# A change to a kernel

A Trainium2 kernel in raw Bass. Each change is traced through the code before it is run; then its result is given, and at the end why.

## The inputs

From the reference program:

~~~python
kernel_name = 'mk_flamingo_gated_d2_seqx_r8_19c38b'
~~~

The reference program's inputs, by name, type and shape:

~~~text
x: float32 [8, 128, 512]
ctx_4096: float32 [8, 128, 512]
mask_1x1xSxS2_ff0: float32 [1, 1, 128, 128]
g_xattn: float32 [2]
g_ffn: float32 [2]
L0_xattn_q_proj_w: float32 [4096, 512]
L0_xattn_k_proj_w: float32 [1024, 512]
L0_xattn_v_proj_w: float32 [1024, 512]
L0_xattn_o_proj_w: float32 [512, 4096]
L0_xattn_q_norm_w: float32 [128]
L0_xattn_k_norm_w: float32 [128]
L0_ffn_up: float32 [16, 32, 128]
L0_ffn_down: float32 [16, 128, 32]
L0_ffn_perm: int32 [512]
L1_xattn_Wt: float32 [128, 128]
L1_xattn_Wp: float32 [128, 128]
L1_xattn_Wg: float32 [128, 128]
L1_xattn_Wz: float32 [128, 16]
L1_xattn_gn_w: float32 [128]
L1_xattn_gn_b: float32 [128]
L1_ffn_gate_w: float32 [8, 512]
L1_ffn_gate_b: float32 [8]
L1_ffn_expert_w: float32 [8, 512, 512]
L1_ffn_expert_b: float32 [8, 512]
~~~

## The kernel

This version passes the check below. Parts that the changes do not touch are left out, as marked.

~~~python
from contextlib import ExitStack
import concourse.bass as bass
from concourse.bass import IndirectOffsetOnAxis
from concourse import mybir
F32 = mybir.dt.float32
F32R = mybir.dt.float32r
I32 = mybir.dt.int32
ALU = mybir.AluOpType
ACT = mybir.ActivationFunctionType
LN_EXP_SET = "natural_log_exp_and_others"
AX_X = mybir.AxisListType.X
P = 128
B = 8
HB = B // 2
D = 512
KT = D // P
T = B * P
HG = 4
G = 8
UNITS = G * B
# ... lines 21 to 32 left out
SLOTS = 6
# ... lines 34 to 36 left out
QTOK = 2 * P
HALVES = ((0, HB), (HB, B))
THIRDS = ((0, HB), (HB, HB + 2), (HB + 2, B))
# ... lines 40 to 46 left out
def newton_rsqrt(eng, sem, count, half, seed, tmp, out, three_halves):
# ... lines 48 to 51 left out
    eng.tensor_tensor(tmp, three_halves[:, 0:tmp.shape[1]], tmp, ALU.subtract).then_inc(sem, 1)
# ... lines 53 to 58 left out
def updates_with_stats(dve, s, update, updated, bn_done, mv_done, xval_done, groups):
    for lo, hi in groups:
        for i in range(lo, hi + 2):
            if i < hi:
                update(i).then_inc(updated, 1)
            if lo + 1 <= i <= hi:
                dve.wait_ge(updated, i)
                dve.bn_stats(s.bn[:, i - 1, :], s.x[:, i - 1, :]).then_inc(bn_done, 1)
            if i >= lo + 2:
                dve.wait_ge(bn_done, i - 1)
                dve.bn_aggr(s.mv[:, i - 2, :], s.bn[:, i - 2, :]).then_inc(mv_done, 1)
        layernorm_var(dve, s, mv_done, hi, slice(lo, hi)).then_inc(xval_done, 1)
# ... lines 71 to 73 left out
def layernorm_var(dve, s, step, count, cols):
    dve.wait_ge(step, count)
    return dve.tensor_scalar(s.xval[:, cols], s.mv[:, cols, 1], EPS, 0.5, ALU.add, ALU.mult)
# ... lines 77 to 81 left out
    def sem(self, name):
        self.sems.append(self.nc.alloc_semaphore(name))
        return self.sems[-1]
# ... lines 85 to 87 left out
def project_kv(nc, d, s):
    with ExitStack() as ctx:
# ... lines 90 to 135 left out
        kv_ps = s.ps[0:3]
        kT_ps = s.ps[3:5]
        xT_ps = s.ps[5:7]
# ... lines 139 to 144 left out
        def _(sp):
# ... lines 146 to 149 left out
            for dst, src in ((s.ident[:, :], d.ident), (qw[:, :], d.qw), (kw[:, :], d.kw),
# ... lines 151 to 154 left out
            for dst, src in ((s.up[:, :, :], d.up), (s.down[:, :], d.down), (s.perm_col[:, :], d.perm_col),
                             (s.wt[:, :], d.wt), (s.wzT[:, :], d.wzT), (s.wgT[:, :], d.wgT), (s.wpT[:, :], d.wpT),
                             (s.group_mean[:, :], d.group_mean), (s.gn_w[:, :], d.gn_w), (s.gn_b[:, :], d.gn_b)):
# ... lines 158 to 184 left out
        def _(act):
# ... lines 186 to 192 left out
            act.activation(s.tgates[:, :], s.gates[:, :], ACT.Tanh).then_inc(gates_ready, 1)
# ... lines 194 to 227 left out
        def _(pool):
            pool.memset(s.c15[:, :], 1.5).then_inc(s.c15_set, 1)
            pool.wait_ge(s.c15_set, 1)
            for i in range(NK):
                pool.wait_ge(sumsq_done, i + 1)
                reached(pool, rstd_done, i)
                pool.tensor_scalar(val[:, i % 2, :], ss[:, i % 2, :], 0.5 / P, 0.5 * EPS, ALU.mult, ALU.add)\
# ... lines 235 to 244 left out
        def _(dve):
            dve.memset(s.eps[:, :], EPS).then_inc(s.eps_set, 1)
            def split_w(w, kts):
                for kt in kts:
# ... lines 249 to 256 left out
                    dve.tensor_tensor(w_lo[:, w % 2, kt, :], w_raw[:, w % 2, kt, :],
                                      w_hi[:, w % 2, kt, :].bitcast(F32), ALU.subtract).then_inc(w_lo_done, 1)
            for kt in range(KT):
                split_w(0, [kt])
                dve.wait_ge(ctx_hi_done, kt + 1)
                dve.tensor_tensor(ctx_lo[:, kt, 0:HALF], ctx_raw[:, kt, 0:HALF], ctx_hi[:, kt, 0:HALF].bitcast(F32),
                                  ALU.subtract).then_inc(ctx_lo_done, 1)
            dve.wait_ge(small_ld, 16 * 5)
            dve.tensor_tensor(qkw[:, :], qw[:, :], kw[:, :], ALU.mult).then_inc(qkw_done, 1)
            for kt in range(KT):
                dve.wait_ge(ctx_hi_done, KT + kt + 1)
                dve.tensor_tensor(ctx_lo[:, kt, HALF:T], ctx_raw[:, kt, HALF:T], ctx_hi[:, kt, HALF:T].bitcast(F32),
                                  ALU.subtract).then_inc(ctx_lo_done, 1)
            dve.wait_ge(qkw_done, 1)
            for i in range(NU):
# ... lines 272 to 294 left out
                if i == HB + B:
                    dve.wait_ge(stats_step, 2 * B)
                    dve.tensor_scalar(xval[:, :], mv[:, :, 1], EPS, 0.5, ALU.add, ALU.mult).then_inc(xval_done, 1)
                if XT0 - 1 <= i < XT0 - 1 + B:
# ... lines 299 to 301 left out
                    dve.tensor_scalar(xln[:, n % 2, :], s.x[:, n, :], mv[:, n, 0:1], xrstd[:, n:n + 1],
                                      ALU.subtract, ALU.mult).then_inc(xln_done, 1)
                if XT0 <= i < XT0 + B:
                    n = i - XT0
                    dve.wait_ge(xT_hi_done, n + 1)
                    dve.tensor_tensor(s.xT_lo[:, :, n * P:(n + 1) * P], blocks(xT_ps[n % 2][:, :]),
                                      s.xT_hi[:, :, n * P:(n + 1) * P].bitcast(F32), ALU.subtract)\
                        .then_inc(xT_lo_done, 1)
        @block.tensor
        def _(pe):
            for i in range(NU):
# ... lines 313 to 318 left out
                tok = slice(b * P, (b + 1) * P)
                for kt in range(KT):
# ... lines 321 to 324 left out
                    hi, lo = w_hi[:, w % 2, kt, :], w_lo[:, w % 2, kt, :]
                    pe.matmul(kv_ps[i % 3][:, :], ctx_hi[:, kt, tok], hi, start=(kt == 0), stop=False)
                    pe.matmul(kv_ps[i % 3][:, :], ctx_lo[:, kt, tok], hi, start=False, stop=False)
                    last = pe.matmul(kv_ps[i % 3][:, :], ctx_hi[:, kt, tok], lo, start=False, stop=(kt == KT - 1))
                last.then_inc(kv_done, 1)
                if 2 <= i < NK + 2:
# ... lines 331 to 335 left out
                    for h in range(HG):
                        last = pe.transpose(kT_ps[n % 2][:, h * P:(h + 1) * P], k_sb[:, n % 2, h * P:(h + 1) * P],
                                            s.ident[:, :])
                    last.then_inc(kT_done, 1)
                if XT0 <= i < XT0 + B:
# ... lines 341 to 343 left out
                    for kt in range(KT):
                        last = pe.transpose(xT_ps[n % 2][:, kt * P:(kt + 1) * P], xln[:, n % 2, kt * P:(kt + 1) * P],
                                            s.ident[:, :])
# ... lines 347 to 349 left out
def attention(nc, d, s, block):
    with ExitStack() as ctx:
# ... lines 352 to 392 left out
        ss_done, same_done, picked_done = m.sem("ss_done"), m.sem("same_row_done"), m.sem("ss_picked")
        sumsq_done, ln_done, seed_done = m.sem("q_sumsq"), m.sem("q_ln"), m.sem("q_seeded")
        newton, rstd_done = m.sem("q_newton"), m.sem("q_rstd_done")
        half_done = m.sem("q_half_done")
        qT_copied = m.sem("qT_copied")
        s_done, masked, max_done = m.sem("s_done"), m.sem("masked"), m.sem("max_done")
        exp_done, rsum_done, p_done = m.sem("exp_done"), m.sem("rsum_done"), m.sem("p_done")
        pT_done, pT_hi_done, pT_lo_done = m.sem("pT_done"), m.sem("pT_hi_done"), m.sem("pT_lo_done")
# ... lines 401 to 406 stand in the diff
            return isinstance(g, int) and g == G - 1 and b == last
        q_ps, o_ps = s.ps[0:2], s.ps[2:4]
        ss_ps, s_ps, pT_ps, oT_ps = s.ps[4], s.ps[5], s.ps[6], s.ps[7]
        def run(eng, stages, last_stages):
            def step(g, odd, b):
                last = isinstance(g, int) and 8 * g + b >= UNITS - QAHEAD
                for stage, ahead in last_stages if last else stages:
                    u = 8 * g + b + ahead
                    if not isinstance(u, int) or 0 <= u < UNITS:
# ... lines 416 to 430 left out
        LN2_LAST = {HB - 1: slice(0, HB), HB + 1: slice(HB, HB + 2), B - 1: slice(HB + 2, B)}
        C45 = LN2_LAST[HB + 1]
        def unit_of(b):
            return b // HB, b % HB, slice(b // HB * HALF, (b // HB + 1) * HALF)
        @block.sync
        def _(sp):
# ... lines 437 to 479 left out
            sp.dma_start(s.ctx_nat[:, :, :], d.ctx).then_inc(s.ctx_nat_ld, 16)
        @block.scalar
        def _(act):
            act.wait_ge(qeps_set, 1)
            def oT_split(u, b, g, odd):
                act.wait_ge(pv_done, u + 1)
# ... lines 486 to 502 left out
            def pT_split(u, b, g, odd):
                act.wait_ge(pT_done, u + 1)
                reached(act, pv_done, u)
# ... lines 506 to 522 left out
            def v_split(u, b, g, odd):
                reached(act, v_ld[b // 4], 16 * g)
                reached(act, pv_done, u - 3)
# ... lines 526 to 563 left out
            def copy_z(*bs):
                for n in bs:
# ... lines 566 to 579 left out
        def _(pool):
            def v_split(u, b, g, odd):
                pool.wait_ge(v_hi_done, u + 1)
                pool.tensor_tensor(v_lo[:, b % 4, :], v_raw[:, b, :], v_hi[:, b % 4, :].bitcast(F32), ALU.subtract)\
# ... lines 584 to 588 left out
            def wq_split(kt):
                def stage(u, b, g, odd):
# ... lines 591 to 593 left out
                    pool.tensor_tensor(wq_lo[odd][:, kt, :], wq_raw[:, kt, :], wq_hi[odd][:, kt, :].bitcast(F32),
                                       ALU.subtract).then_inc(wq_lo_done, 1)
                return stage
            def wo_split(h):
                def stage(u, b, g, odd):
# ... lines 599 to 601 left out
                    pool.tensor_tensor(wo_lo[odd][:, h, :], wo_raw[:, h, :], wo_hi[odd][:, h, :].bitcast(F32),
                                       ALU.subtract).then_inc(wo_lo_done, 1)
# ... lines 604 to 614 left out
            def normalise_x(n):
                pool.tensor_scalar(xln2[:, n, :], s.x[:, n, :], mv[:, n, 0:1], s.xrstd[:, n:n + 1],
                                   ALU.subtract, ALU.mult).then_inc(xln_done[0], 1)
# ... lines 618 to 638 left out
        def _(dve):
# ... lines 640 to 643 left out
            dve.wait_ge(s.ones_set, 3)
            dve.tensor_copy(s.ones_r[:, :], s.ones[:, :]).then_inc(s.ones_set, 1)
            for k in range(EXTRA):
                dve.memset(s.steps[:, k:k + 1], float(P * (k + 1))).then_inc(s.ones_set, 1)
            dve.tensor_reduce(same[:, :], s.ident[:, :].rearrange("p (q t) -> p t q", t=ROWS), axis=AX_X, op=ALU.add)\
# ... lines 649 to 654 stand in the diff
                dve.tensor_tensor(oT_lo[:, :], oT_ps[:, :], oT_hi[:, :].bitcast(F32), ALU.subtract)\
                    .then_inc(oT_lo_done, 1)
            def mask_max(u, b, g, odd):
                c, bb, _ = unit_of(b)
                dve.wait_ge(s_done, u + 1)
# ... lines 660 to 662 left out
                for h in range(HG):
                    cols = slice(h * P, (h + 1) * P)
                    last = dve.scalar_tensor_tensor(out=p_sb[:, b % 2, cols], in0=s_ps[:, cols],
                                                    scalar=rstd[:, c, h * HB + bb:h * HB + bb + 1], in1=mask[:, :],
                                                    op0=ALU.mult, op1=ALU.add)
# ... lines 668 to 671 left out
            def pick_sums(u, b, g, odd):
# ... lines 673 to 678 left out
                dve.tensor_tensor(picked[:, :, :], blocks(ss_ps[:, :], HG * HB),
                                  same[:, :].unsqueeze(1).to_broadcast([P, HG * HB, ROWS]), ALU.mult).then_inc(picked_done, 1)
                dve.wait_ge(picked_done, half + 1)
                reached(dve, ln_done, half - 1)
                dve.tensor_reduce(ss[:, c, :], picked[:, :, :], axis=AX_X, op=ALU.add).then_inc(sumsq_done, 1)
            def q_half(u, b, g, odd):
# ... lines 685 to 689 left out
                dve.tensor_scalar(val[:, c, :], ss[:, c, :], 0.5, 0.5 * P * EPS, ALU.mult, ALU.add).then_inc(half_done, 1)
# ... lines 691 to 694 left out
            def pT_split(u, b, g, odd):
                dve.wait_ge(pT_hi_done, u + 1)
                dve.tensor_tensor(pT_lo[:, :], pT_ps[:, :], pT_hi[:, :].bitcast(F32), ALU.subtract)\
                    .then_inc(pT_lo_done, 1)
            def accumulate(u, b, g, odd):
                dve.wait_ge(o_done, u + 1)
                reached(dve, acc_done, u)
                dve.scalar_tensor_tensor(out=s.x[:, b, :], in0=o_ps[b % 2][:, :], scalar=s.tgates[:, 0:1],
                                         in1=s.x[:, b, :], op0=ALU.mult, op1=ALU.add).then_inc(acc_done, 1)
# ... lines 704 to 709 left out
            def split_bias(u, b, g, odd):
                if isinstance(g, int) and g == 0 and b == B - 1:
                    dve.wait_ge(s.exp_b_split, 1)
                    dve.tensor_tensor(s.exp_b_lo[:, :], s.exp_b[:, :], s.exp_b_hi[:, :].bitcast(F32), ALU.subtract)\
# ... lines 714 to 720 left out
            def normalise_ln2(u, b, g, odd):
                if after(u, b, g, HB - 1):
# ... lines 723 to 725 left out
                    for n in (2, 3):
                        dve.tensor_scalar(xln2[:, n, :], s.x[:, n, :], mv[:, n, 0:1], s.xrstd[:, n:n + 1],
                                          ALU.subtract, ALU.mult).then_inc(xln_done[1], 1)
            def normalise_ln2_45(u, b, g, odd):
                if after(u, b, g, HB + 1):
                    dve.wait_ge(xrstd_done, 2)
                    for n in (HB, HB + 1):
                        dve.tensor_scalar(xln2[:, n, :], s.x[:, n, :], mv[:, n, 0:1], s.xrstd[:, n:n + 1],
                                          ALU.subtract, ALU.mult).then_inc(xln_done[1], 1)
# ... lines 735 to 743 left out
        def _(pe):
# ... lines 745 to 754 left out
            def q_proj(u, b, g, odd):
# ... lines 756 to 758 left out
                head = slice(h * P, (h + 1) * P)
                for kt in range(KT):
                    if b == 0 and not (isinstance(g, int) and g == 0):
                        pe.wait_ge(wq_lo_done, 4 * g - 3 + kt)
                    hi, lo = wq_hi[odd][:, kt, head], wq_lo[odd][:, kt, head]
                    xh, xl = s.xT_hi[:, kt, toks], s.xT_lo[:, kt, toks]
                    pe.matmul(q_ps[b % 2][:, :], hi, xh, start=(kt == 0), stop=False)
                    pe.matmul(q_ps[b % 2][:, :], hi, xl, start=False, stop=False)
                    last = pe.matmul(q_ps[b % 2][:, :], lo, xh, start=False, stop=(kt == KT - 1))
                last.then_inc(q_done, 1)
            def sum_squares(u, b, g, odd):
# ... lines 770 to 773 left out
                reached(pe, picked_done, 2 * g + b // HG)
# ... lines 775 to 779 left out
            def p_transpose(u, b, g, odd):
                pe.wait_ge(p_done, u + 1)
                reached(pe, pT_lo_done, u)
                for h in range(HG):
                    last = pe.transpose(pT_ps[:, h * P:(h + 1) * P], p_sb[:, b % 2, h * P:(h + 1) * P],
                                        s.ident[:, :])
# ... lines 786 to 799 left out
            def values(u, b, g, odd):
# ... lines 801 to 807 left out
                pe.matmul(oT_ps[:, :], v_hi[:, b % 4, :], pT_lo[:, :], start=False, stop=True).then_inc(pv_done, 1)
            def transpose_x(u, b, g, odd):
                if after(u, b, g, HB - 1):
                    pe.wait_ge(s.z_copied[1], 1)
                    pe.wait_ge(squared, UNITS)
                    pe.wait_ge(qT_copied, UNITS)
                    pe.wait_ge(picked_done, UNITS // HG)
                    pe.wait_ge(masked, UNITS)
                    for n in range(HB):
                        pe.wait_ge(xln_done[n // 2], n % 2 + 1)
                        for kt in range(KT):
                            last = pe.transpose(xT_ps[n][:, kt * P:(kt + 1) * P], xln2[:, n, kt * P:(kt + 1) * P],
                                                s.ident[:, :])
                        last.then_inc(xT_done, 1)
            def transpose_x45(u, b, g, odd):
                if after(u, b, g, HB + 1):
                    pe.wait_ge(xT_copied[1], 3)
                    pe.wait_ge(xT_copied[0], 1)
                    for n in (HB, HB + 1):
                        pe.wait_ge(xln_done[1], n - 1)
                        for kt in range(KT):
                            last = pe.transpose(xT_ps[n - 2][:, kt * P:(kt + 1) * P], xln2[:, n, kt * P:(kt + 1) * P],
                                                s.ident[:, :])
# ... lines 831 to 833 left out
            def z01(u, b, g, odd):
                if after(u, b, g, B - 2):
                    pe.wait_ge(s.ctx_nat_ld, 16)
                    pe.wait_ge(squared, UNITS)
                    pe.wait_ge(qT_copied, UNITS)
# ... lines 839 to 854 left out
def middle(nc, d, s, block):
    with ExitStack() as ctx:
# ... lines 857 to 860 left out
        xT, yU, xg, yT = s.xT2, s.yU, s.xg, s.yT
# ... lines 862 to 864 left out
        dev = m.sb("dev", [P, B])
# ... lines 866 to 869 left out
        newton, xrstd_done = s.xnewton2, s.xrstd2_done
        xln_done, xT_done, xT_copied = s.xln2_done, s.xT2_done, s.xT2_copied
        ctx_nat_ld = s.ctx_nat_ld
        xT_stored = [m.sem(f"xT2_stored{c}") for c in range(3)]
        gathered = [m.sem(f"xg_gathered{n}") for n in range(3 * KT)]
# ... lines 875 to 881 stand in the diff
        dev_step, gvar_done, gvar_copied = m.sem("dev_step"), m.sem("gvar_done"), m.sem("gvar_copied")
        col_step = m.sem("col_step")
        y_done, x_done, xval3_done = m.sem("y_done"), m.sem("x2_done"), m.sem("xval3_done")
        bn_done, mv_done = m.sem("bn3_done"), m.sem("mv3_done")
        xln3_ln, xseed3_done, xrstd3_done = m.sem("xln3_ln"), m.sem("xseed3_done"), m.sem("xrstd3_done")
        newton4, negm_done = m.sem("newton_y"), m.sem("neg_mean3_done")
        newton3, xshift3_done, xln3_done = m.sem("newton3"), m.sem("xshift3_done"), m.sem("xln3_done")
# ... lines 889 to 891 left out
        res_done, ctx_scaled, centred = m.sem("res_done"), m.sem("ctx_scaled"), m.sem("centred")
        s.res_done, s.centred, s.row_done, s.p_done, s.att_done = res_done, centred, row_done, p_done, att_done
        s.g_copied3, s.yrstd_done, s.xln3_done = g_copied, yrstd_done, xln3_done
        xT_ps, z_ps = {6: s.ps[0], 7: s.ps[1]}, {4: s.ps[6], 5: s.ps[7], 6: s.ps[2], 7: s.ps[3]}
        up_ps = [s.pairs[i] for i in (3, 2, 1)]
        yT_ps, g_ps = s.ps[0:2], s.ps[6:8]
        y_ps, p_ps, sm_ps = [s.ps[i] for i in (0, 2, 3)], [s.ps[i] for i in (4, 5, 0, 2)], s.ps[1]
# ... lines 899 to 904 stand in the diff
            q, jt = divmod(k - KT, KT)
            return jt, slice(HALF + q * QTOK, HALF + (q + 1) * QTOK)
        def hidden(k, j):
            if k < KT:
                return hid[:, 4 * (k % 2) + 2 * j:4 * (k % 2) + 2 * j + 2, :]
            return hid[:, 2 * (k % 4):2 * (k % 4) + 2, :].rearrange("p a (c n) -> p (a c) n", n=QTOK)[:, 2 * j:2 * j + 2, :]
# ... lines 911 to 913 left out
        def _(sp):
            for pair in range(HB):
                c = (0, 0, 1, 2)[pair]
                by_act, by_dve = ((2, 0), (3, 1), (4, 2), (0, 4))[pair]
                reached(sp, xT_copied[1], by_act)
                reached(sp, xT_copied[0], by_dve)
                lo = THIRDS[c][0] * P
# ... lines 921 to 930 stand in the diff
            for e in (4, 5, 0, 1, 2, 3):
                sp.dma_start(s.exp_w[:, e, :, :], d.exp_w[e]).then_inc(s.exp_ld[e // 2], 16)
        @block.scalar
        def _(act):
            def copy_z(b):
# ... lines 936 to 944 left out
            def copy_g(b):
                act.wait_ge(g_done, b + 1)
                act.activation(s.g[:, b, :], g_ps[b % 2][:, :], ACT.Copy).then_inc(g_copied, 1)
            def seed3(c):
                cols = slice(*THIRDS[c])
                act.wait_ge(mv_done, THIRDS[c][1])
                reached(act, xrstd3_done, c)
# ... lines 952 to 960 stand in the diff
            act.preload_act_table(ACT.Gelu)
            for k in range(PACKS):
                toks = pack(k)[1]
                if k < 2:
                    act.wait_ge(xT_done, HB + 2 + 2 * k)
                reached(act, down_done, hidden_free(k))
                for j in range(2):
                    act.wait_ge(up_done, 4 * k + 2 * j + 2)
                    act.activation(hidden(k, j), up_ps[(2 * k + j) % 3][:, :, 0:toks.stop - toks.start], ACT.Gelu)\
# ... lines 970 to 992 stand in the diff
            act.activation(yseed[:, :], yln[:, :], ACT.Exp, scale=-0.5).then_inc(yseed_done, 1)
        @block.gpsimd
        def _(pool):
            def scale_ctx(bs):
                for b in bs:
                    pool.tensor_scalar(ctx_res[:, b, :], s.ctx_nat[:, b, :], s.tgates[:, 1:2], s.tb[:, 0:1],
                                       ALU.mult, ALU.add).then_inc(ctx_scaled, 1)
            def scatter(c, jt):
                lo, hi = THIRDS[c]
                pool.wait_ge(yT_copied, c * KT + jt + 1)
                pool.indirect_dma_start(out=d.yT_scr[c],
                                        out_offset=IndirectOffsetOnAxis(ap=s.perm_col[:, jt:jt + 1], axis=0),
                                        in_=yT[:, jt, lo * P:hi * P], in_offset=None).then_inc(scattered[c], 16)
            def rstd3(c):
                cols = slice(*THIRDS[c])
                pool.wait_ge(xseed3_done, c + 1)
                pool.wait_ge(xval3_done, c + 1)
# ... lines 1010 to 1013 left out
                pool.tensor_tensor(xshift[:, cols], negm[:, cols], xrstd[:, cols], ALU.mult).then_inc(xshift3_done, 1)
            def add_ctx(*bs):
                for b in bs:
                    pool.wait_ge(ctx_scaled, b + 1)
                    pool.wait_ge(x_done, b + 1)
                    pool.tensor_tensor(ctx_res[:, b, :], s.x[:, b, :], ctx_res[:, b, :], ALU.add).then_inc(res_done, 1)
            def gather(c):
                lo, hi = THIRDS[c]
                pool.wait_ge(xT_stored[c], 16 * (hi - lo) // 2)
                for jt in range(KT):
                    pool.indirect_dma_start(out=xg[:, jt, lo * P:hi * P], out_offset=None, in_=d.xT_scr[c],
# ... lines 1025 to 1039 stand in the diff
                scatter(1, jt)
            for jt in range(KT):
                scatter(2, jt)
            add_ctx(0, 1)
# ... lines 1044 to 1052 stand in the diff
                dve.wait_ge(z_done, b + 1)
                dve.tensor_copy(s.z[:, b, :], z_ps[b][:, :]).then_inc(z_copied[0], 1)
            def normalise2(b):
                dve.tensor_scalar(xln2[:, b, :], s.x[:, b, :], mv[:, b, 0:1], xrstd[:, b:b + 1],
                                  ALU.subtract, ALU.mult).then_inc(xln_done[1], 1)
            def copy_xT(b):
                dve.wait_ge(xT_done, b + 1)
                dve.tensor_copy(xT[:, :, b * P:(b + 1) * P], blocks(xT_ps[b][:, :])).then_inc(xT_copied[0], 1)
            def z_stats(b):
                dve.wait_ge(z_copied[0], 1) if b == B - 1 else dve.wait_ge(z_copied[1], b + 1)
# ... lines 1063 to 1070 stand in the diff
            dve.wait_ge(xrstd_done, 3)
            normalise2(6)
            normalise2(7)
            copy_z(7)
            copy_xT(6)
            copy_xT(7)
            z_stats(0)
            for k in range(PACKS):
                jt, toks = pack(k)
                dve.wait_ge(down_done, k + 1)
                dve.tensor_copy(yT[:, jt, toks], yT_ps[k % 2][:, 0:toks.stop - toks.start]).then_inc(yT_copied, 1)
                if k < B - 1:
                    z_stats(k + 1)
            def update_x(b):
                dve.wait_ge(y_done, b + 1)
                return dve.scalar_tensor_tensor(out=s.x[:, b, :], in0=y_ps[b % 3][:, :], scalar=s.tgates[:, 2:3],
                                                in1=s.x[:, b, :], op0=ALU.mult, op1=ALU.add)
            def negate_mean(c):
                cols = slice(*THIRDS[c])
                dve.tensor_scalar(negm[:, cols], mv[:, cols, 0], -1.0, None, ALU.mult).then_inc(negm_done, 1)
            def product(b):
                dve.wait_ge(p_done, b + 1)
                reached(dve, row_done, b - 1)
                dve.wait_ge(g_copied, b + 1)
# ... lines 1095 to 1123 stand in the diff
                product(b)
            dve.wait_ge(att_done, 1)
            dve.wait_ge(gvar_copied, 1)
            dve.tensor_tensor(yu[:, :], att_ps[:, 0:B], s.gvar[:, :], ALU.mult).then_inc(att_step, 1)
            dve.wait_ge(att_step, 1)
            dve.tensor_tensor(yvar[:, :], att_ps[:, 0:B], yu[:, :], ALU.mult).then_inc(att_step, 1)
            dve.tensor_scalar(att[:, :], att_ps[:, 0:B], 16.0, s.tw[:, 0:1], ALU.mult, ALU.mult).then_inc(att_step, 1)
            dve.wait_ge(att_step, 2)
            dve.tensor_scalar(yval[:, :], yvar[:, :], EPS, 0.5, ALU.add, ALU.mult).then_inc(yval_done, 1)
# ... lines 1133 to 1138 left out
        @block.tensor
        def _(pe):
            def z_product(b):
                pe.matmul(z_ps[b][:, :], mT[:, :], s.ctx_nat[:, b, :], start=True, stop=True).then_inc(z_done, 1)
            def g_product(b):
# ... lines 1144 to 1150 stand in the diff
                                        yU[:, kt, b * P:(b + 1) * P], s.ident[:, :])
                last.then_inc(y_done, 1)
            def p_product(b):
                pe.wait_ge(xln3_done, b + 1)
                if b in (2, 3):
                    pe.wait_ge(x_done, b + 5)
                reached(pe, row_done, b - 3)
                pe.matmul(p_ps[b % 4][:, :], s.wpT[:, :], xln[:, b % HB, :], start=True, stop=True)\
                    .then_inc(p_done, 1)
            pe.wait_ge(s.pT_lo_done, UNITS)
            z_product(4)
            pe.wait_ge(s.oT_lo_done, UNITS)
            z_product(5)
            pe.wait_ge(s.acc_done, UNITS)
            z_product(6)
            z_product(7)
            def transpose_x(b):
                pe.wait_ge(xln_done[1], b - 1)
                pe.wait_ge(s.z_copied[1], b - 3)
                for kt in range(KT):
                    last = pe.transpose(xT_ps[b][:, kt * P:(kt + 1) * P], xln2[:, b, kt * P:(kt + 1) * P], s.ident[:, :])
                last.then_inc(xT_done, 1)
            def up(k):
                jt, toks = pack(k)
                pe.wait_ge(gathered[jt if k < KT else k], 16)
                for i in range(HG):
# ... lines 1177 to 1186 left out
                    rows = slice(FD * i, FD * (i + 1))
                    pe.matmul(up_ps[(2 * k + i // 2) % 3][:, i % 2, 0:toks.stop - toks.start], s.up[rows, jt, :],
                              xg[rows, jt, toks], start=True, stop=True).then_inc(up_done, 1)
            def down(k):
                jt, toks = pack(k)
# ... lines 1192 to 1195 left out
                for i in range(HG):
                    hh = HG * jt + i
# ... lines 1198 to 1203 left out
            transpose_x(7)
            for k in range(1, PACKS):
                up(k)
                down(k - 1)
            down(PACKS - 1)
# ... lines 1209 to 1234 stand in the diff
                p_product(b)
            pe.wait_ge(row_done, B)
            pe.matmul(att_ps[:, 0:B], s.group_mean[:, :], row[:, :], start=True, stop=True).then_inc(att_done, 1)
def experts(nc, d, s, block):
    with ExitStack() as ctx:
# ... lines 1240 to 1254 left out
        x3_done, bn_done, mv_done = m.sem("x3_done"), m.sem("bn4_done"), m.sem("mv4_done")
# ... lines 1256 to 1263 left out
        scattered, xs_ld = m.sem("scattered"), [m.sem(f"xs_ld{i}") for i in range(SLOTS)]
# ... lines 1265 to 1270 left out
        x3T_ps, logit_ps = [s.ps[i] for i in (2, 3, 4, 5)], (s.ps[1], s.ps[0])
        gateT_ps = rank_ps = s.ps[6:8]
        xsT_ps, y_ps = [s.ps[i] for i in (4, 5)], [s.ps[i] for i in (0, 2, 3)]
        count_ps = s.ps[1]
        warm_ps = s.ps[6]
# ... lines 1276 to 1284 left out
        def _(sp):
# ... lines 1286 to 1288 left out
            sp.wait_ge(scattered, 16 * B)
# ... lines 1290 to 1304 left out
        def _(act):
            def seed(c):
                cols = slice(c * HB, (c + 1) * HB)
                act.wait_ge(mv_done, HB * (c + 1))
# ... lines 1309 to 1353 left out
        def _(pool):
            def rstd(c):
                cols = slice(c * HB, (c + 1) * HB)
# ... lines 1357 to 1360 left out
            def scatter(c):
                pool.wait_ge(xshift_done, c + 1)
                pool.wait_ge(pos_done, c + 1)
                for b in range(c * HB, (c + 1) * HB):
                    pool.indirect_dma_start(out=d.sorted_rows, out_offset=IndirectOffsetOnAxis(ap=pos_i[:, b:b + 1], axis=0),
                                            in_=xrow[:, b, :], in_offset=None).then_inc(scattered, 16)
# ... lines 1367 to 1381 left out
        def _(dve):
            over = lambda ap, n=HB: ap.unsqueeze(1).to_broadcast([P, n, E])
            def update(b):
                dve.wait_ge(s.res_done, b + 1)
                dve.scalar_tensor_tensor(out=xrow[:, b, 0:D], in0=s.z[:, b, :], scalar=s.a_col[:, b:b + 1],
                                         in1=s.ctx_res[:, b, :], op0=ALU.mult, op1=ALU.add).then_inc(x3_done, 1)
            def stats(b):
                dve.wait_ge(x3_done, b + 1)
                dve.bn_stats(s.bn[:, b, :], xrow[:, b, 0:D]).then_inc(bn_done, 1)
            def aggregate(b):
                dve.wait_ge(bn_done, b + 1)
                dve.bn_aggr(mv[:, b, :], s.bn[:, b, :]).then_inc(mv_done, 1)
            def shift(c):
                dve.wait_ge(xrstd_done, c + 1)
                cols = slice(c * HB, (c + 1) * HB)
                dve.scalar_tensor_tensor(out=xrow[:, cols, SHIFT], in0=mv[:, cols, 0], scalar=-1.0, in1=xrow[:, cols, RSTD],
                                         op0=ALU.mult, op1=ALU.mult).then_inc(xshift_done, 1)
            def choose(c):
                cols, n = slice(c * HB, (c + 1) * HB), 5 * c
# ... lines 1401 to 1405 left out
                dve.tensor_tensor(logit[:, cols, :], logit[:, cols, :], over(s.gate_b[:, :]), ALU.add).then_inc(gate_step, 1)
# ... lines 1407 to 1412 left out
                dve.scalar_tensor_tensor(out=cand[:, cols, :], in0=cand[:, cols, :], scalar=float(E),
                                         in1=over(s.eid[:, :]), op0=ALU.mult, op1=ALU.add).then_inc(gate_step, 1)
# ... lines 1415 to 1420 left out
                dve.tensor_reduce(hot_sum[:, c, :], hot[:, cols, :].rearrange("p b e -> p e b"), axis=AX_X, op=ALU.add)\
                    .then_inc(hot_summed, 1)
            def position(c):
                cols = slice(c * HB, (c + 1) * HB)
                dve.wait_ge(rank_done, c + 1)
                dve.tensor_tensor(place[:, cols, :], rank_ps[c][:, 0:HB * E].rearrange("p (b e) -> p b e", b=HB),
                                  over(s.base[:, :]), ALU.add).then_inc(place_step, 1)
# ... lines 1428 to 1430 left out
                dve.tensor_reduce(pos[:, cols], place[:, cols, :], axis=AX_X, op=ALU.add).then_inc(pos_summed, 1)
                dve.wait_ge(pos_summed, c + 1)
                dve.tensor_copy(pos_i[:, cols], pos[:, cols]).then_inc(pos_done, 1)
            def half_var(c):
                dve.wait_ge(mv_done, HB * (c + 1))
                dve.tensor_scalar(xval[:, c * HB:(c + 1) * HB], mv[:, c * HB:(c + 1) * HB, 1], EPS, 0.5, ALU.add, ALU.mult)\
                    .then_inc(xval_done, 1)
            def list_tiles():
# ... lines 1439 to 1442 left out
                dve.tensor_reduce(tiles[:, :], fuller[:, :, :], axis=AX_X, op=ALU.add).then_inc(list_step, 1)
# ... lines 1444 to 1447 left out
                dve.tensor_reduce(end[:, :], below[:, :, :], axis=AX_X, op=ALU.add).then_inc(list_step, 1)
# ... lines 1449 to 1452 left out
                dve.tensor_reduce(tile_e[:, :], past[:, :, 0:E - 1], axis=AX_X, op=ALU.add).then_inc(list_step, 1)
# ... lines 1454 to 1456 left out
                dve.tensor_reduce(begin[:, :], past[:, :, 0:E - 1], axis=AX_X, op=ALU.add).then_inc(list_step, 1)
                dve.tensor_copy(tile_i[:, :], tile_e[:, :]).then_inc(tile_done, 1)
                dve.scalar_tensor_tensor(out=tile_row[:, :], in0=tile_e[:, :], scalar=float(T), in1=s.extra_row[:, :],
                                         op0=ALU.mult, op1=ALU.add).then_inc(list_step, 1)
                dve.wait_ge(list_step, 9)
                dve.scalar_tensor_tensor(out=tile_row[:, :], in0=begin[:, :], scalar=-float(P), in1=tile_row[:, :],
                                         op0=ALU.mult, op1=ALU.add).then_inc(list_step, 1)
                dve.wait_ge(list_step, 10)
                dve.tensor_copy(row_i[:, :], tile_row[:, :]).then_inc(tile_done, 1)
            def split_w(n):
                e = ORDER[n]
                for kt in range(KT):
                    dve.wait_ge(w_hi_done, KT * n + kt + 1)
                    dve.tensor_tensor(s.ew_lo[:, e, kt, :], s.exp_w[:, e, kt, :], s.ew_hi[:, e, kt, :].bitcast(F32),
                                      ALU.subtract).then_inc(w_lo_done, 1)
# ... lines 1472 to 1511 left out
            def split_x(t):
                dve.wait_ge(xsT_hi_done, t + 1)
                dve.tensor_tensor(xsT_lo[:, t % 2, :], xsT_ps[t % 2][:, :], xsT_hi[:, t % 2, :].bitcast(F32),
                                  ALU.subtract).then_inc(xsT_lo_done, 1)
            def add_y(t):
                slot = t % SLOTS
                dve.wait_ge(y_done, t + 1)
                dve.scalar_tensor_tensor(out=xs[:, slot, 0:D], in0=y_ps[t % 3][:, :], scalar=s.tgates[:, 3:4],
                                         in1=xs[:, slot, 0:D], op0=ALU.mult, op1=ALU.add).then_inc(res_done, 1)
# ... lines 1521 to 1525 left out
        def _(pe):
            def transpose_x3(b):
                pe.wait_ge(x3_done, b + 1)
                reached(pe, x3T_copied, b - 3)
                for kt in range(KT):
                    last = pe.transpose(x3T_ps[b % 4][:, kt * P:(kt + 1) * P], xrow[:, b, kt * P:(kt + 1) * P], s.ident[:, :])
                last.then_inc(x3T_done, 1)
                keep_warm(2)
            def keep_warm(n):
                for i in range(n):
                    pe.matmul(logit_ps[1][:, 0:P], s.ident[:, :], s.g[:, 0, 0:P], start=True, stop=True)
# ... lines 1537 to 1561 left out
            def ranks(c):
                pe.wait_ge(hot_done, c + 1)
                cols = lambda k: slice(k * E, HB * E)
# ... lines 1565 to 1585 left out
            def transpose_tile(t):
                pe.wait_ge(xn_done, t + 1)
                reached(pe, xsT_lo_done, t - 1)
                for kt in range(KT):
                    last = pe.transpose(xsT_ps[t % 2][:, kt * P:(kt + 1) * P], xn[:, t % 2, kt * P:(kt + 1) * P], s.ident[:, :])
                last.then_inc(xsT_done, 1)
            def multiply(t):
# ... lines 1593 to 1604 left out
                for kt in range(KT):
                    if t < E:
                        pe.wait_ge(w_lo_done, KT * t + kt + 1)
                    cols = slice(kt * P, (kt + 1) * P)
# ... lines 1609 to 1615 left out
def flamingo(nc, a, out):
# ... lines 1617 to 1622 left out
    d.ident, d.qw, d.kw, d.mask = a["ident"], a["q_norm"], a["k_norm"], a["mask"]
# ... lines 1624 to 1627 left out
    d.wt, d.wzT, d.wgT, d.wpT = a["wt"], a["wzT"], a["wgT"], a["wpT"]
    d.group_mean, d.gn_w, d.gn_b = a["group_mean"], a["gn_w"], a["gn_b"]
# ... lines 1630 to 1637 left out
    d.xT_scr = [nc.dram_tensor(f"xT_scr{c}", (D, (hi - lo) * P), F32, kind="Internal").ap()
                for c, (lo, hi) in enumerate(THIRDS)]
    d.yT_scr = [nc.dram_tensor(f"yT_scr{c}", (D, (hi - lo) * P), F32, kind="Internal").ap()
                for c, (lo, hi) in enumerate(THIRDS)]
# ... lines 1642 to 1645 left out
    with ExitStack() as ctx:
# ... lines 1647 to 1649 left out
        s.ps = [s.pairs[i // 2][:, i % 2, :] for i in range(8)]
# ... lines 1651 to 1659 left out
        s.xT2 = s.yU = s.at("xT2", [P, KT, T], 112)
# ... lines 1661 to 1664 left out
        s.ident = m.sb("ident_sb", [P, P])
        s.gates, s.tgates = m.sb("gates", [P, 4]), m.sb("tgates", [P, 4])
# ... lines 1667 to 1670 left out
        s.wt, s.wzT, s.wgT, s.mT = (m.sb(n, [P, P]) for n in ("wt", "wzT", "wgT", "mT"))
        s.wpT, s.group_mean, s.perm_col = m.sb("wpT", [P, P]), m.sb("group_mean", [P, P]), m.sb("perm_col", [P, KT], I32)
        s.up, s.down = m.sb("up", [P, KT, P]), m.sb("down", [P, D])
        s.gn_w, s.gn_b, s.tw, s.tb = (m.sb(n, [P, 1]) for n in ("gn_w", "gn_b", "tw", "tb"))
        s.zmv, s.gmean, s.gvar = m.sb("zmv", [P, B, 2]), m.sb("gmean", [P, B]), m.sb("gvar", [P, B])
        s.nmean, s.a_col = m.sb("nmean", [P, B]), m.sb("a_col", [P, B])
# ... lines 1677 to 1681 left out
        s.ones, s.steps, s.fold = m.sb("ones", [P, P]), m.sb("steps", [P, EXTRA]), m.sb("fold", [P, E])
        s.ones_r = m.sb("ones_r", [P, P], F32R)
        s.exp_b = s.at("exp_b", [E, D], 112)
        s.exp_b_hi, s.exp_b_lo = s.at("exp_b_hi", [E, D], 114, F32R), s.at("exp_b_lo", [E, D], 116, F32R)
        s.recycled_flag, s.recycled = m.sb("recycled_flag", [P, 1]), m.sem("recycled")
# ... lines 1687 to 1693 stand in the diff
        s.xln2_done, s.xT2_done = [m.sem(f"xln2_done{i}") for i in range(3)], m.sem("xT2_done")
        s.xT2_copied = [m.sem(f"xT2_copied{i}") for i in range(2)]
        with ExitStack() as stage:
            with ExitStack() as weights:
                w = Mem(nc, weights)
# ... lines 1699 to 1714 left out
def kernel(**inputs):
# ... lines 1716 to 1723 left out
    arrays = {
# ... lines 1725 to 1741 left out
        "wgT": i["L1_xattn_Wg"].T,
        "wpT": i["L1_xattn_Wp"].T,
        "gn_w": i["L1_xattn_gn_w"].reshape(P, 1),
        "gn_b": i["L1_xattn_gn_b"].reshape(P, 1),
# ... lines 1746 to 1749 left out
        "ident": np.eye(P, dtype=np.float32),
# ... lines 1751 to 1768 left out
~~~

## The check

Each version is built for the chip and then run in the instruction-level simulator with its race detector on. The run must end, and the outputs must be finite and agree with the reference within bounds. A version can fail by a data race, a semaphore race, a deadlock, NaN or inf, wrong values, a read of memory that it has not written, or a refusal by the build. The simulator fills memory that was never written with NaN and refuses most reads of bytes that still belong to an earlier tile. The race detector takes semaphore waits and drains, with what follows from them, as order. Queue order serves between TensorE's matmuls and transposes, except in the row-tile case below; on another engine it does not order a compute instruction's write after an earlier compute instruction's read, whatever the distance. It also counts as data races, when nothing orders them, two engines on one PSUM bank and 32-partition quadrant, reads included; two matmuls from different row tiles of one tiling mode into one bank and quadrant; and two Pool instructions in which different Q7 cores both read or both write the same 16 partitions, the cores being counted from each operand's start partition. A wait on an engine's compute instruction covers its earlier compute instructions. Most reads of SBUF or PSUM bytes last written under another tensor's name are refused, padding included.

## Change 1, to the kernel above

~~~diff
--- before.py
+++ after.py
@@ -401,6 +401,7 @@
         pv_done, oT_hi_done, oT_lo_done = m.sem("pv_done"), m.sem("oT_hi_done"), m.sem("oT_lo_done")
         o_done, acc_done = m.sem("o_done"), m.sem("acc_done")
         s.stage_sems = m.sems
+        s.pv_done, s.picked_done = pv_done, picked_done
         s.q_done, s.o_done, s.acc_done, s.pT_lo_done, s.oT_lo_done = q_done, o_done, acc_done, pT_lo_done, oT_lo_done
         xT_ps, z_ps = [s.ps[i] for i in (0, 1, 4, 5)], [s.ps[i] for i in (0, 3, 0, 1)]
         def after(u, b, g, last):
@@ -649,6 +650,8 @@
                 .then_inc(same_done, 1)
             dve.wait_ge(same_done, 1)
             dve.wait_ge(mT_done, 1)
+            dve.tensor_tensor(s.tw[:, :], s.gn_w[:, :], s.tgates[:, 1:2], ALU.mult).then_inc(s.cols_set, 1)
+            dve.tensor_tensor(s.tb[:, :], s.gn_b[:, :], s.tgates[:, 1:2], ALU.mult).then_inc(s.cols_set, 1)
             dve.tensor_copy(s.mT[:, :], oT_ps[:, 0:P]).then_inc(mT_copied, 1)
             def oT_split(u, b, g, odd):
                 dve.wait_ge(oT_hi_done, u + 1)
@@ -875,7 +878,7 @@
         up_done, gelu_done, down_done = m.sem("up_done"), m.sem("gelu_done"), m.sem("down_done")
         yT_copied = m.sem("yT_copied")
         scattered = [m.sem(f"yT_scattered{c}") for c in range(3)]
-        yU_ld = [m.sem(f"yU_ld{i}") for i in range(3)]
+        yU_ld = [m.sem(f"yU_ld{i}") for i in range(B // 2)]
         z_done, z_copied = s.z_done, s.z_copied
         g_done, g_copied = m.sem("g_done"), m.sem("g_copied")
         zbn_done, zmv_done, gmean_done = m.sem("zbn_done"), m.sem("zmv_done"), m.sem("gmean_done")
@@ -899,6 +902,7 @@
         att_ps = s.ps[6]
         PACKS = 3 * KT
         C67 = slice(HB + 2, B)
+        WARM = 12
         def pack(k):
             if k < KT:
                 return k, slice(0, HALF)
@@ -921,10 +925,14 @@
                 tok = slice(pair * QTOK, (pair + 1) * QTOK)
                 sp.dma_start(d.xT_scr[c][:, tok.start - lo:tok.stop - lo].rearrange("(k p) n -> p k n", p=P),
                              xT[:, :, tok]).then_inc(xT_stored[c], 16)
-            for c, (lo, hi) in enumerate(THIRDS):
-                sp.wait_ge(scattered[c], 16 * KT)
-                sp.dma_start(yU[:, :, lo * P:hi * P], d.yT_scr[c].rearrange("(k p) n -> p k n", p=P))\
-                    .then_inc(yU_ld[c], 16)
+            for i in range(B // 2):
+                c = max(i - 1, 0)
+                if i != 1:
+                    sp.wait_ge(scattered[c], 16 * KT)
+                lo = THIRDS[c][0] * P
+                tok = slice(i * QTOK, (i + 1) * QTOK)
+                sp.dma_start(yU[:, :, tok], d.yT_scr[c][:, tok.start - lo:tok.stop - lo].rearrange("(k p) n -> p k n", p=P))\
+                    .then_inc(yU_ld[i], 16)
             for e in (6, 7):
                 sp.dma_start(s.exp_w[:, e, :, :], d.exp_w[e]).then_inc(s.exp_ld[e // 2], 16)
             sp.wait_ge(y_done, B)
@@ -952,9 +960,9 @@
                 act.activation(xln3[:, cols], mv[:, cols, 1], ACT.Ln, bias=s.eps[:, 0:1]).then_inc(xln3_ln, 1)
                 act.wait_ge(xln3_ln, c + 1)
                 act.activation(xseed[:, cols], xln3[:, cols], ACT.Exp, scale=-0.5).then_inc(xseed3_done, 1)
-            def normalise3(c):
-                act.wait_ge(xshift3_done, c + 1)
-                for b in range(*THIRDS[c]):
+            def normalise3(*bs):
+                for b in bs:
+                    act.wait_ge(xshift3_done, 1 if b < HB else b // 2)
                     reached(act, p_done, b - HB + 1)
                     act.activation(xln[:, b % HB, :], s.x[:, b, :], ACT.Identity, bias=xshift[:, b:b + 1],
                                    scale=xrstd[:, b:b + 1]).then_inc(xln3_done, 1)
@@ -970,23 +978,27 @@
                         .then_inc(gelu_done, 1)
             act.preload_act_table_set(LN_EXP_SET)
             def centre(*bs):
-                act.wait_ge(col_step, 3)
+                act.wait_ge(col_step, 1)
                 for b in bs:
                     act.activation(s.z[:, b, :], s.z[:, b, :], ACT.Identity, bias=s.nmean[:, b:b + 1]).then_inc(centred, 1)
-            for b in range(5):
-                copy_g(b)
+            copy_g(0)
+            copy_g(1)
+            centre(0, 1)
+            copy_g(2)
+            centre(2, 3, 4, 5)
+            copy_g(3)
+            copy_g(4)
             seed3(0)
             copy_g(5)
+            normalise3(0, 1)
+            seed3(1)
+            normalise3(2, 3)
             copy_g(6)
-            normalise3(0)
-            seed3(1)
-            centre(0, 1)
-            normalise3(1)
+            seed3(2)
+            normalise3(4)
             copy_g(7)
-            seed3(2)
-            centre(2)
-            normalise3(2)
-            centre(3, 4, 5, 6, 7)
+            normalise3(5, 6, 7)
+            centre(6, 7)
             act.wait_ge(att_step, 2)
             act.activation(yln[:, :], yvar[:, :], ACT.Ln, bias=s.eps[:, 0:1]).then_inc(yln_done, 1)
             act.wait_ge(yln_done, 1)
@@ -1025,15 +1037,16 @@
                                             in_offset=IndirectOffsetOnAxis(ap=s.perm_col[:, jt:jt + 1], axis=0))\
                         .then_inc(gathered[c * KT + jt], 16)
             gather(0)
+            pool.wait_ge(ctx_nat_ld, 16)
+            pool.wait_ge(s.cols_set, 2)
+            pool.wait_ge(s.pv_done, UNITS)
+            pool.wait_ge(s.picked_done, UNITS // HG)
+            scale_ctx(range(4))
             gather(1)
-            pool.wait_ge(ctx_nat_ld, 16)
-            pool.wait_ge(col_step, 2)
-            scale_ctx(range(2))
+            scale_ctx(range(4, B))
             gather(2)
-            scale_ctx(range(2, 4))
             for jt in range(KT):
                 scatter(0, jt)
-                scale_ctx(range(4 + jt, 5 + jt))
             nc.clear_and_free_semaphores(s.stage_sems)
             pool.memset(s.recycled_flag[:, :], 0.0).then_inc(s.recycled, 1)
             for jt in range(KT):
@@ -1044,9 +1057,9 @@
             rstd3(0)
             add_ctx(2, 3)
             rstd3(1)
-            add_ctx(4, 5)
+            add_ctx(4)
             rstd3(2)
-            add_ctx(6, 7)
+            add_ctx(5, 6, 7)
         @block.vector
         def _(dve):
             def copy_z(b):
@@ -1063,8 +1076,6 @@
                 dve.bn_stats(zbn[:, b, :], s.z[:, b, :]).then_inc(zbn_done, 1)
                 dve.wait_ge(zbn_done, b + 1)
                 dve.bn_aggr(s.zmv[:, b, :], zbn[:, b, :]).then_inc(zmv_done, 1)
-            dve.tensor_tensor(s.tw[:, :], s.gn_w[:, :], s.tgates[:, 1:2], ALU.mult).then_inc(col_step, 1)
-            dve.tensor_tensor(s.tb[:, :], s.gn_b[:, :], s.tgates[:, 1:2], ALU.mult).then_inc(col_step, 1)
             dve.wait_ge(xseed_done, 3)
             newton_rsqrt(dve, newton, 6, xval[:, C67], xseed[:, C67], xtmp[:, C67], xrstd[:, C67], s.c15)\
                 .then_inc(xrstd_done, 1)
@@ -1095,29 +1106,25 @@
                 dve.tensor_tensor_reduce(out=prod[:, b % 2, :], in0=p_ps[b % 4][:, :], in1=s.g[:, b, :],
                                          scale=1.0, scalar=0.0, op0=ALU.mult, op1=ALU.add,
                                          accum_out=row[:, b:b + 1]).then_inc(row_done, 1)
-            updates_with_stats(dve, s, update_x, x_done, bn_done, mv_done, xval3_done, THIRDS[:1])
-            negate_mean(0)
             dve.wait_ge(gmean_done, 1)
+            dve.tensor_copy(s.gmean[:, :], sm_ps[:, 0:B]).then_inc(dev_step, 1)
+            dve.wait_ge(zmv_done, B)
+            dve.wait_ge(dev_step, 1)
+            dve.tensor_scalar(s.nmean[:, :], s.gmean[:, :], -1.0, None, ALU.mult).then_inc(col_step, 1)
+            dve.tensor_tensor(dev[:, :], s.zmv[:, :, 0], s.gmean[:, :], ALU.subtract).then_inc(dev_step, 1)
+            dve.wait_ge(dev_step, 2)
+            dve.tensor_tensor(dev[:, :], dev[:, :], dev[:, :], ALU.mult).then_inc(dev_step, 1)
+            dve.wait_ge(dev_step, 3)
+            dve.tensor_tensor(dev[:, :], dev[:, :], s.zmv[:, :, 1], ALU.add).then_inc(dev_step, 1)
             dve.wait_ge(s.gate_ld, 16 * GATE_LOADS)
             dve.wait_ge(s.ones_set, 4 + EXTRA)
             dve.scalar_tensor_tensor(out=s.gate_c[:, :, 0:E], in0=sm_ps[:, 320:320 + E].unsqueeze(1).to_broadcast([P, KT, E]),
                                      scalar=-1.0 / D, in1=s.gate_w[:, :, :], op0=ALU.mult, op1=ALU.add)\
                 .then_inc(s.gate_centred, 1)
-            dve.tensor_copy(s.gmean[:, :], sm_ps[:, 0:B]).then_inc(dev_step, 1)
-            dve.wait_ge(zmv_done, B)
-            dve.wait_ge(dev_step, 1)
-            dve.tensor_tensor(dev[:, :], s.zmv[:, :, 0], s.gmean[:, :], ALU.subtract).then_inc(dev_step, 1)
-            dve.tensor_scalar(s.nmean[:, :], s.gmean[:, :], -1.0, None, ALU.mult).then_inc(col_step, 1)
-            dve.wait_ge(dev_step, 2)
-            dve.tensor_tensor(dev[:, :], dev[:, :], dev[:, :], ALU.mult).then_inc(dev_step, 1)
-            dve.wait_ge(dev_step, 3)
-            dve.tensor_tensor(dev[:, :], dev[:, :], s.zmv[:, :, 1], ALU.add).then_inc(dev_step, 1)
-            updates_with_stats(dve, s, update_x, x_done, bn_done, mv_done, xval3_done, THIRDS[1:2])
-            negate_mean(1)
-            product(0)
-            updates_with_stats(dve, s, update_x, x_done, bn_done, mv_done, xval3_done, THIRDS[2:3])
-            negate_mean(2)
-            for b in range(1, B):
+            for c in range(3):
+                updates_with_stats(dve, s, update_x, x_done, bn_done, mv_done, xval3_done, THIRDS[c:c + 1])
+                negate_mean(c)
+            for b in range(B):
                 if b == B - 2:
                     dve.wait_ge(gvar_done, 1)
                     dve.tensor_scalar(s.gvar[:, :], sm_ps[:, 256:256 + B], 256.0, None, ALU.mult).then_inc(gvar_copied, 1)
@@ -1144,7 +1151,7 @@
                 reached(pe, g_copied, b - 1)
                 pe.matmul(g_ps[b % 2][:, :], s.wgT[:, :], s.ctx_nat[:, b, :], start=True, stop=True).then_inc(g_done, 1)
             def transpose_y(b):
-                pe.wait_ge(yU_ld[0 if b < HB else b // 2 - 1], 16)
+                pe.wait_ge(yU_ld[b // 2], 16)
                 reached(pe, x_done, b - 2)
                 for kt in range(KT):
                     last = pe.transpose(y_ps[b % 3][:, kt * P:(kt + 1) * P],
@@ -1209,26 +1216,29 @@
             for b in range(2):
                 g_product(b)
             pe.wait_ge(yT_copied, PACKS)
-            for b in range(HB):
-                transpose_y(b)
             pe.wait_ge(zmv_done, B)
             pe.wait_ge(s.gate_ld, 16 * GATE_LOADS)
             pe.wait_ge(s.ones_set, 4)
             for kt in range(KT):
                 pe.matmul(sm_ps[:, 320:320 + E], s.ones[:, :], s.gate_w[:, kt, 0:E], start=(kt == 0), stop=(kt == KT - 1))
             pe.matmul(sm_ps[:, 0:B], s.group_mean[:, :], s.zmv[:, :, 0], start=True, stop=True).then_inc(gmean_done, 1)
-            for b in range(2, 6):
-                g_product(b)
+            g_product(2)
+            for i in range(WARM):
+                pe.matmul(s.ps[4][:, 0:P], s.ident[:, :], s.z[:, 0, 0:P], start=True, stop=True)
+            for b in range(HB):
+                transpose_y(b)
+            g_product(3)
             transpose_y(4)
             transpose_y(5)
+            g_product(4)
+            g_product(5)
+            transpose_y(6)
+            transpose_y(7)
             g_product(6)
             p_product(0)
-            transpose_y(6)
-            transpose_y(7)
             g_product(7)
-            p_product(1)
-            p_product(2)
-            p_product(3)
+            for b in range(1, HB):
+                p_product(b)
             pe.wait_ge(dev_step, 4)
             pe.matmul(sm_ps[:, 256:256 + B], s.group_mean[:, :], dev[:, :], start=True, stop=True).then_inc(gvar_done, 1)
             for b in range(HB, B):
@@ -1687,7 +1697,7 @@
         s.gate_ld, s.gate_centred, s.a_done, s.token_set = m.sem("gate_ld"), m.sem("gate_centred"), m.sem("a_done"), m.sem("token_set")
         s.filled, s.ones_set, s.exp_b_ld = m.sem("filled"), m.sem("ones_set"), m.sem("exp_b_ld")
         s.exp_b_split, s.exp_b_stored = m.sem("exp_b_split"), m.sem("exp_b_stored")
-        s.ctx_nat_ld = m.sem("ctx_nat_ld")
+        s.ctx_nat_ld, s.cols_set = m.sem("ctx_nat_ld"), m.sem("cols_set")
         s.mid_ld, s.z_done, s.z_copied = m.sem("mid_ld"), m.sem("z_done"), [m.sem(f"z_copied{i}") for i in range(2)]
         s.mT_copied, s.xval2_done, s.xln2_ln = m.sem("mT_copied"), m.sem("xval2_done"), m.sem("xln2_ln")
         s.xseed2_done, s.xnewton2, s.xrstd2_done = m.sem("xseed2_done"), m.sem("xnewton2"), m.sem("xrstd2_done")
~~~

### Trace

1. Hunks in order.
- `attention`: publishes `s.pv_done`, `s.picked_done`.
- `attention` DVE prologue: `s.tw` and `s.tb` are computed here, each incrementing `s.cols_set`.
- `yU_ld` grows from 3 to 4 semaphores.
- `WARM = 12`.
- SP: the yU loads become four 256-token loads.
- ACT: `normalise3(*bs)` waits `1 if b < HB else b // 2`; `centre` waits `col_step` 1 instead of 3; the call order changes.
- Pool: `scale_ctx` is moved ahead of `gather(1)` and after it, with waits on `cols_set`, `pv_done`, `picked_done`; `add_ctx` is regrouped.
- DVE: the tw/tb writes leave `middle`; the gmean/nmean/dev block precedes all updates; `product(0)` joins the loop.
- PE: `transpose_y` waits `yU_ld[b // 2]`; the group-mean matmul comes first; 12 warm matmuls write `s.ps[4][:, 0:P]` and read `s.z[:, 0, 0:P]`; the g, y and p products are reordered.
- `flamingo`: allocates `cols_set`.

2. tw/tb. The inputs are `s.gn_w`, `s.gn_b` (loaded in `project_kv`) and `s.tgates` (written there by ACT under `gates_ready`). The lines that end that stage are left out. Inside `middle`, Pool's `scale_ctx` reads `s.tb` after `pool.wait_ge(s.cols_set, 2)`, and exactly two increments exist. DVE's own read of `s.tw` in `att` lies far later, with many DVE waits between. `col_step` now receives one increment, from `nmean`, and `centre` waits for 1, so the counts agree.

3. yU loads. For i=0, c=0: SP waits `scattered[0]` 64 and moves tokens 0–255. For i=1, c=0: no new wait, tokens 256–511, lo=0, source columns 256–511 of a 512-wide scratch. For i=2, c=1: lo=512, tokens 512–767, source 0–255. For i=3, c=2: lo=768, source 0–255. Each semaphore gets one 16. `transpose_y(b)` waits `yU_ld[b // 2]`: tiles 0,1 use 0 and tiles 6,7 use 3. The shapes and waits match.

4. Pool ahead of `gather(1)`. Does waiting on `pv_done` before `clear_and_free_semaphores(s.stage_sems)` create a clear hazard? The new waits sit on Pool itself, before the clear in Pool's own order. `pv_done` reaches 64 through `values`; `picked_done` reaches 16, the same number `transpose_x` already waits for. The bytes under `ctx_res` are declared in left-out lines, so which tensors it overlays cannot be checked. `gather(1)` now comes after 4 scalings, which need only loads and finished attention, so no cycle arises. `res_done` stays in b order: 0,1,2,3,4,5,6,7.

5. `normalise3` thresholds. `rstd3(c)` increments `xshift3_done` once per third. Tiles 0–3 need 1, 4 and 5 give 2, 6 and 7 give 3. These match THIRDS.

6. Deadlock among PE, ACT and DVE.
- PE issues the mean matmul, then `g_product(2)`, which needs `g_copied` 1 from `copy_g(0)`.
- ACT `centre(0, 1)` needs `col_step` 1, which DVE gives after `gmean_done` and `zmv_done`, both independent of ACT at that point.
- `copy_g(2)` needs `g_done` 3, already issued. `g_product(3)` needs `g_copied` 2.
- `transpose_y(3)` needs `x_done` 1, available once DVE passes the dev block.
- `copy_g(4)` and `copy_g(5)` follow PE's `g_product(4)` and `(5)`, which need `transpose_y(5)`, hence `x_done` 3.
- `normalise3(0, 1)` needs Pool's `rstd3(0)`, preceded by `add_ctx(0, 1)`, which needs only `x_done` 2.
- `p_product(0)` needs `xln3_done` 1. `copy_g(6)` needs `g_done` 7, before `p_product(0)` on PE.
- `normalise3(4)` needs `p_done` 1; `copy_g(7)` needs `g_done` 8.
- `p_product(3)` needs `x_done` 8, and DVE finishes all updates without waiting on p.

No cycle.

7. Bank of `sm_ps` (`s.ps[1]`). The `gate_c` read of `sm_ps[:, 320:320 + E]` now follows the fourth `dev_step` increment. Could PE's `wait_ge(dev_step, 4)` let the 256-column matmul collide with it? Between them PE executes `p_product(3)`, with `pe.wait_ge(x_done, b + 5)` = 8. `x_done` comes from DVE updates later in DVE's queue than the `gate_c` instruction, so that wait covers the read.

8. Other banks. `y_ps` is banks 0, 2, 3. `p_ps[2]` = bank 0, last used by y tile 6, and `p_product(2)` waits `x_done` 7; `p_ps[3]` = bank 2, y tile 7, waits 8. Warm matmuls write bank 4. Its earlier users are `up_ps` pair 2, read by Gelu on ACT. `pe.wait_ge(yT_copied, PACKS)` covers the last `down`; whether `down` waits `gelu_done` is in left-out lines, but the Gelu output is its operand. `p_product(0)` in bank 4 follows on the same TensorE queue. PSUM is in order.

9. Warm matmuls' operand. Each reads `s.z[:, 0, 0:P]`:
`pe.matmul(s.ps[4][:, 0:P], s.ident[:, :], s.z[:, 0, 0:P], start=True, stop=True)`.
z tile 0 was written before `zmv_done` 8, which PE waited for, so the read-after-write side holds. Who writes it next? ACT:
`act.activation(s.z[:, b, :], s.z[:, b, :], ACT.Identity, bias=s.nmean[:, b:b + 1])` with b=0, in place over all 512 columns, including 0–127.

What orders the 12 reads before that write? `centre(0, 1)` is preceded on ACT by `copy_g(0)`, `copy_g(1)` (`g_done` 1 and 2) and waits `col_step` 1. `col_step` 1 comes from DVE's `nmean`, after `dev_step` 1, after `gmean_done` 1. `gmean_done` is attached to the `sm_ps[:, 0:B]` matmul. The PE order is that matmul, `g_product(2)`, then the warm loop. Every semaphore on the chain to `centre(0)` is incremented by a PE instruction ahead of the warm loop. The warm matmuls carry no increment, and the first later one is `y_done` from `transpose_y(0)`, which ACT has not met: `copy_g(2)`, the first ACT wait for a later g, comes after `centre(0, 1)` and needs only `g_done` 3, itself before the loop.

10. Could DVE carry an order? Before `nmean`, DVE waits `gmean_done`, `zmv_done` and `dev_step` 1; `update_x`, which waits `y_done`, now comes after the whole block. So no path exists. The Trainium skill's overview says engines run in parallel, synchronize only through semaphores, and that unsynced access to the same memory is a real hazard. ACT's write of `s.z[:, 0, 0:128]` is therefore unordered with PE's reads.

11. Values: the warm product in bank 4 is overwritten by `p_product(0)` with `start=True`, so the numbers stay right. The unordered pair needs no unlucky timing to exist. The forecast is that the race detector reports PE's warm reads of `s.z` against ACT's `centre(0)`; the unseen overlay under `ctx_res` is a weaker, unconfirmed risk of the same class.

Verdict before the run: it fails with a data race (chance of passing: 5 in 100).

### Result

The version failed with a data race.

~~~text
RaceCondition: Single-core race (core 0)
WRITE(z_56) without proper synchronization with prior op READ(z_56) which is PE instruction #2938, but this WRITE is only synchronized with PE instructions through #2928.
Prior Instruction I-7828 :  PE Matmult out=[dt.float32@banks2_set:[[1024, 128], [1, 128]]] in=[dt.float32@z_56_set:[[4096, 128], [1, 128]], dt.float32@ident_sb_set:[[128, 128], [1, 128]]] start_tensor_calc=True stop_tensor_calc=True tile_size=(128, 128) tile_position=(0, 0) 
Current Instruction I-7207 : ACT Activation wait:S[col_step]>=1 out=[dt.float32@z_56_set:[[4096, 128], [1, 512]]] in=[dt.float32@z_56_set:[[4096, 128], [1, 512]], dt.float32@nmean_set:[[8, 128], [1, 1]], 1, 0] func=ActivationFunctionType.Identity  update:S[centred]++1
~~~

## Trying a fix

Step 9 found it: the prior PE Matmult reading `z_56` is #2938, a warm matmul; ACT's write, waiting `col_step` 1, is ordered only through PE #2928. The warm operand must be a tensor that nobody rewrites; `s.ident` is resident and keeps `centre(0, 1)` early.

~~~diff
--- before.py
+++ after.py
@@ -1225,5 +1225,5 @@
             g_product(2)
             for i in range(WARM):
-                pe.matmul(s.ps[4][:, 0:P], s.ident[:, :], s.z[:, 0, 0:P], start=True, stop=True)
+                pe.matmul(s.ps[4][:, 0:P], s.ident[:, :], s.ident[:, :], start=True, stop=True)
             for b in range(HB):
                 transpose_y(b)
~~~

The warm loop no longer touches `s.z`, so `centre(0, 1)` has no unordered PE reader. `s.ident` is already the stationary operand of the same matmuls and of earlier transposes, no printed later line writes it, and its product is overwritten by `p_product(0)`. Counts and space stay the same. The remaining risk is a second race that the first hid, most likely under the unprinted placement of `ctx_res`, which Pool now writes earlier. Chance of passing: 85 in 100.

The patched version passed the check.

The run confirms that replacing the warm operand leaves no fault the check finds; the patched version was not run on a chip. The patch cures the fault and gives up no overlap. Two statements of the try go too far: "must be a tensor that nobody rewrites", since a counted wait on the last warm matmul would serve too; and "stationary operand" of "earlier transposes", since `out = in.T @ identity` makes the identity moving there.

## Why change 1 failed

The case is decided by the check's rule: across engines only semaphore waits, drains and what follows from them give order. A wait on a PE compute instruction covers PE's earlier compute instructions, so a count raised ahead of the warm loop says nothing about the loop.

Before the change this stage had no warm loop, and no printed PE line of it read `s.z`, so by the printed lines `centre` had no TensorE reader to wait for.

On a chip the outputs would not suffer, by the code (not run): a late read cannot damage ACT's write, and bank 4 is overwritten by `p_product(0)` with `start=True` before anything reads it. The Trainium skill's overview calls unsynced access a real hazard in general, but here the value is discarded.

The trace in hindsight. The forecast of a data race was right, by the right cause: steps 9 and 10 decided it and hold in substance.

Two phrases are false. In step 6, `add_ctx(0, 1)` "needs only `x_done` 2": it also waits `pool.wait_ge(ctx_scaled, b + 1)`, so `ctx_scaled` 2. Pool itself supplies this earlier through `scale_ctx(range(4))`, so the no-cycle finding stands. In step 9, "Every semaphore on the chain" is incremented by PE: `dev_step` and `col_step` are incremented by DVE, and it is `gmean_done` that ties the chain to PE.

Steps 2, 4 and 8 touched left-out lines: the end of `project_kv`, the placement of `ctx_res`, and the waits in `down`. The weaker doubt about `ctx_res` is settled for the simulator, since the patched version keeps the same `scale_ctx` order and passes.

To carry over. When dummy matmuls are added to keep TensorE busy, check every operand for a later write on another engine, and whether the waits that lead to that write, directly or through other engines, reach back to a PE compute instruction, or a drain, at or after the last dummy that reads the operand.
